# A change to a kernel

A Trainium2 kernel in raw Bass. Each change is traced through the code before it is run; then its result is given, and at the end why.

## The inputs

From the reference program:

~~~python
kernel_name = 'mk_seq_postln_d2_jaxref_r8_aa3fa8'
~~~

The reference program's inputs, by name, type and shape:

~~~text
L0_attn_x: float32 [4, 512, 128]
L0_attn_W_dkv: float32 [128, 32]
L0_attn_W_uk: float32 [32, 512]
L0_attn_W_uv: float32 [32, 512]
L0_attn_W_dq: float32 [128, 64]
L0_attn_W_uq: float32 [64, 512]
L0_attn_W_qr: float32 [64, 256]
L0_attn_W_kr: float32 [128, 32]
L0_attn_W_out: float32 [512, 128]
L0_attn_idx_wq: float32 [128, 256]
L0_attn_idx_wk: float32 [128, 64]
L0_attn_idx_w: float32 [4]
L0_attn_raw_delta: float32 [16]
L0_ffn_input_ids: int32 [2, 64]
L0_ffn_gate_w: float32 [16, 128]
L0_ffn_gate_b: float32 [16]
L0_ffn_w13: float32 [16, 128, 128]
L0_ffn_w2: float32 [16, 128, 64]
L0_ffn_w13_s: float32 [128, 128]
L0_ffn_w2_s: float32 [128, 64]
L1_attn_in_proj_w: float32 [512, 128]
L1_attn_conv_w: float32 [256, 1, 4]
L1_attn_conv_b: float32 [256]
L1_attn_x_proj_w: float32 [40, 256]
L1_attn_dt_proj_w: float32 [256, 8]
L1_attn_dt_proj_b: float32 [256]
L1_attn_A_log: float32 [256, 16]
L1_attn_D: float32 [256]
L1_attn_out_proj_w: float32 [128, 256]
L1_ffn_wg: float32 [128, 8]
L1_ffn_W: float32 [8, 128, 128]
L1_ffn_b: float32 [8, 128]
~~~

## The kernel

This version passes the check below. Parts that the changes do not touch are left out, as marked.

~~~python
from contextlib import ExitStack, contextmanager
import numpy as np
import concourse.bass as bass
from concourse import mybir
F32 = mybir.dt.float32
F16 = mybir.dt.float16
BF16 = mybir.dt.bfloat16
U32 = mybir.dt.uint32
ALU = mybir.AluOpType
ACT = mybir.ActivationFunctionType
AX = mybir.AxisListType
B, L, D = 4, 512, 128
P = 128
NT = L // P
NH, DH, DR, DC, DQ = 8, 64, 32, 32, 64
HALF = DR // 2
NIH = 4
TOPK, LW = 96, 64
NREM = TOPK - LW
NCOL = P // 4
SCALE = float(DH + DR) ** -0.5
NEG_TOP = -3.0e38
NEG = -1.0e30
NE, INTER, TOP_E = 16, 64, 4
ROUTE = 2.5
DI, DS, DCONV, DTR = 256, 16, 4, 8
# ... lines 27 to 31 left out
    def __init__(self, sem, per, unit=1, first=0):
        self.sem, self.per, self.unit, self.first, self.k = sem, per, unit, first, 0
    def up(self):
        self.k = self.k % self.per + 1
        return self.unit
    def now(self, b):
        return self.at(b, self.k)
    def at(self, b, k):
        row, ahead = b if isinstance(b, tuple) else (b, 0)
        return row * (self.per * self.unit) + (self.first + k + ahead * self.per) * self.unit
def index_width(i):
    return P * i + P - LW
def first_width(i):
    return TOPK if i == 0 else LW
def build(nc, x, w128, w64, consts, setup_c, out, at128, at64, atc, ats):
    with ExitStack() as ctx:
        def sb(name, shape, dt=F32):
            return ctx.enter_context(nc.sbuf_tensor(name, shape, dt))
        def semaphore(name):
            return ctx.enter_context(nc.semaphore(name))
        def signal(name, per, unit=1, first=0):
            s = Signal(semaphore(name), per, unit, first)
            signals[name] = s
            return s
        signals = {}
        bank = [ctx.enter_context(nc.psum_tensor(f"bank{n}", [P, 512], F32)) for n in range(8)]
# ... lines 58 to 75 left out
        def co(name):
            return piece(CO, atc, name)
        def once(name):
# ... lines 79 to 85 stand in the diff
        WQ = sb("WQ", [64, 2, 256])
        WVO = sb("WVO", [P, 2, D])
        trig = sb("trig", [P, 2, 9, HALF])
# ... lines 89 to 97 left out
        XT = sb("XT", [P, L])
        KI = sb("KI", [P, L])
        KT = sb("KT", [P, L])
# ... lines 101 to 115 stand in the diff
        SRd = sb("SRd", [P, 8, 32])
# ... lines 117 to 120 left out
        QA = sb("QA", [P, NH, 2, 32])
        QB = sb("QB", [P, NH, 2, 32])
        KD = QB[:, :, :, :].rearrange("p (n a) k c -> p n a (k c)", n=NT)
# ... lines 124 to 141 stand in the diff
        nml = sb("nml", [P, NH])
# ... lines 143 to 150 left out
        Y1 = sb("Y1", [P, NT, D])
# ... lines 152 to 164 left out
        SG = sb("SG", [P, 2, L])
# ... lines 166 to 171 left out
        U = sb("U", [P, 2, L])
# ... lines 173 to 185 left out
        mk_bf = sb("mk_bf", [P, NT, NE2], BF16)
# ... lines 187 to 198 stand in the diff
        s_load = semaphore("weights_loaded")
        s_later = semaphore("later_weights_loaded")
        set_v = Signal(semaphore("setup_vector"), SET_VEC)
        s_seta = semaphore("setup_scalar")
        s_setp = semaphore("setup_tensor")
        hold_dve, hold_pe = semaphore("hold_vector"), semaphore("hold_tensor")
        hold_pool, hold_sp = semaphore("hold_gpsimd"), semaphore("hold_sync")
# ... lines 206 to 210 left out
        vec = signal("vector_step", PER["vec"])
        vec2 = signal("vector_step_rest", PER["vec2"])
        vec_k = signal("vector_step_keys", PER["vec_k"])
        act_s = signal("scalar_step", PER["act"])
        act_k = signal("scalar_step_keys", PER["act_k"])
        act2 = signal("scalar_step_rest", PER["act2"])
# ... lines 217 to 221 left out
        kr_sp = signal("kr_logs_ready", 1)
# ... lines 223 to 229 stand in the diff
        q_ps = signal("q_in_psum", NT)
        q_sp = signal("q_logs_ready", NT)
        q_rows = signal("q_rows_ready", NT)
# ... lines 233 to 245 stand in the diff
        pr_ok = signal("picked_probs_ready", NT)
        pbd_ok = signal("picked_probs_spread", NT)
        ro_ps = signal("picked_out_in_psum", NT)
# ... lines 249 to 253 left out
        pl_ok = signal("local_probs_ready", 2 * NT)
        pt_ps = signal("local_probs_t_in_psum", 2 * NT)
        pt_sb = signal("local_probs_t_in_sbuf", 2 * NT)
# ... lines 257 to 353 left out
        @block.sync
# ... lines 355 to 370 stand in the diff
                    sp.wait_ge(ro_sb.sem, ro_sb.at(b, i + 1))
                    to = scr[i % 2].rearrange("(b x a) (h e) -> a b h x e", b=4, a=4, h=NH)
                    for a in range(4):
                        for bb in range(4):
                            p0 = 32 * a + 8 * bb
                            sp.dma_start(to[a, bb], RO[p0:p0 + 8, :, :]).then_inc(ro_st.sem, ro_st.up())
                    sp.wait_ge(ro_st.sem, ro_st.at(b, 16 * (i + 1)))
                    if i >= 1:
                        sp.wait_ge(on_ok.sem, on_ok.at(b, i))
                    sp.dma_start(RB[:, :, :].rearrange("p h e -> p (h e)"), scr[i % 2]).then_inc(rb_in.sem, rb_in.up())
# ... lines 381 to 431 left out
        def _(pe):
            mm = pe.matmul
            def turn(o, i_, k=P):
                return pe.transpose(o, i_, ident[0:k, 0:k])
# ... lines 436 to 447 left out
            def keys(b):
                pe.wait_ge(x_in.sem, x_in.at(b, 1))
                pe.sem_inc(hold_pe, 1)
                for i in range(NT):
                    m = turn(bank[0][:, i * P:(i + 1) * P], X[:, i, :])
                m.then_inc(xt_ps.sem, xt_ps.up())
                yield
# ... lines 455 to 461 stand in the diff
                pe.wait_ge(proj_sb.sem, proj_sb.at(b, 1))
                mm(bank[1][0:64, :], w("dq"), XT[:, :], start=True, stop=True).then_inc(proj_ps.sem, proj_ps.up())
# ... lines 464 to 472 left out
                pe.sem_inc(hold_pe, 1)
# ... lines 474 to 493 stand in the diff
                    yield
                    yield
                    pe.wait_ge(q_rows.sem, q_rows.at(b, i + 1))
                    pe.wait_ge(ix_relu.sem, ix_relu.at(b, 4 * i + 4))
                    pe.sem_inc(hold_pe, 1)
# ... lines 499 to 532 left out
                    def local_out(g):
# ... lines 534 to 538 left out
                        for hh in range(4):
                            h = 4 * g + hh
                            first = table[0:W0, 0, 0:DC] if i == 0 else prev_c[:, i - 1, :]
# ... lines 542 to 554 left out
                    yield
# ... lines 556 to 611 stand in the diff
                    yield
                    pe.wait_ge(pbd_ok.sem, pbd_ok.at(b, i + 1))
                    pe.sem_inc(hold_pe, 1)
# ... lines 615 to 621 stand in the diff
                yield
# ... lines 623 to 636 left out
            def rest(b, alone=False):
# ... lines 638 to 651 left out
                def second(p):
                    free = ht_ok if p < 8 else hu_ok
                    pe.wait_ge(free.sem, free.at(b, p + 1))
                    kk = P if p < 8 else 64
# ... lines 656 to 772 left out
        def _(act):
# ... lines 774 to 780 left out
            def keys(b):
                act.wait_ge(xt_ps.sem, xt_ps.at(b, 1))
                A(XT[:, :], bank[0][:, :], ACT.Copy).then_inc(xt_sb.sem, xt_sb.up())
                yield
                for k, dst in enumerate((KI[:, :], QI[:, 0, :], QI[:, 1, :], CQ[:, :])):
                    act.wait_ge(proj_ps.sem, proj_ps.at(b, k + 1))
                    src = bank[1][0:64, :] if k == 3 else bank[1 + k][:, :]
                    A(dst, src, ACT.Copy).then_inc(proj_sb.sem, proj_sb.up())
                act.wait_ge(kv_ps.sem, kv_ps.at(b, 1))
                kr = bank[0][:, 0:256].rearrange("p (n c) -> p n c", n=NT)[:, :, 32:64]
                softplus_logs(b, act_k, kr, [kr_e[:, s, :, :] for s in range(3)], kr_sp)
# ... lines 792 to 807 stand in the diff
                    softplus_logs(b, act_s, bank[0][:, 0:256], [q_e[:, s, :] for s in range(3)], q_sp)
# ... lines 809 to 814 left out
                    A(QBT[:, :, :].rearrange("p a c -> p (a c)"), bank[2][:, :], ACT.Copy).then_inc(qT_sb.sem, qT_sb.up())
                    if i == 0:
                        act.wait_ge(qT_ps.sem, qT_ps.at(b, 2))
                        A(QAT[:, :, :].rearrange("p a c -> p (a c)"), bank[3][:, :], ACT.Copy).then_inc(qT_sb.sem, qT_sb.up())
# ... lines 819 to 829 left out
                    def local_keys(g):
# ... lines 831 to 836 left out
                        A(PLT2[:, :, :].rearrange("p a c -> p (a c)"), bank[1][:, :], ACT.Copy).then_inc(pt_sb.sem, pt_sb.up())
                    local_probs(0)
                    yield
                    if i >= 1:
                        act.wait_ge(oT_ps.sem, oT_ps.at(b, i))
                        A(OT[:, :, :].rearrange("p a c -> p (a c)"), bank[4][:, 256:512], ACT.Copy).then_inc(oT_sb.sem, oT_sb.up())
                    local_keys(0)
                    local_probs(1)
# ... lines 845 to 867 stand in the diff
                    yield
                    act.wait_ge(ro_ps.sem, ro_ps.at(b, i + 1))
# ... lines 870 to 873 left out
                    A(RO[:, :, 0:DC], bank[1][:, 0:256].rearrange("p (x c) -> p x c", x=8), ACT.Copy).then_inc(ro_sb.sem, ro_sb.up())
# ... lines 875 to 999 left out
        def _(pool):
# ... lines 1001 to 1003 left out
            def tiles(b):
                pool.wait_ge(attn_done.sem, attn_done.at(b, 0))
                pool.wait_ge(x_in.sem, x_in.at(b, 1))
# ... lines 1007 to 1025 stand in the diff
                    yield
            def close(b):
# ... lines 1028 to 1059 left out
        def _(dve):
            TT, TS, STT, CP = dve.tensor_tensor, dve.tensor_scalar, dve.scalar_tensor_tensor, dve.tensor_copy
            def keys(b):
# ... lines 1063 to 1070 left out
                CP(table[:, :, 0:DC], kv[:, :, 0:DC])
                CP(prev_c[:, :, :], bank[0][0:64, 288:384].rearrange("p (n c) -> p n c", n=3))
# ... lines 1073 to 1080 stand in the diff
                               trig[:, s, 0:NT, :], ALU.mult)
                m.then_inc(vec_k.sem, vec_k.up())
                dve.wait_ge(vec_k.sem, vec_k.now(b))
                for k in range(2):
# ... lines 1085 to 1100 stand in the diff
                TT(mj[:, :], ml[:, :], RB[:, :, 32], ALU.max).then_inc(vec.sem, vec.up())
                dve.wait_ge(vec.sem, vec.now(b))
                TT(dm[:, 0, :], ml[:, :], mj[:, :], ALU.subtract)
                TT(dm[:, 1, :], RB[:, :, 32], mj[:, :], ALU.subtract).then_inc(dm_ok.sem, dm_ok.up())
                dve.wait_ge(dm_ok.sem, dm_ok.now(b))
            def merge_b(b, i):
# ... lines 1107 to 1109 left out
                TT(den[:, 1, :], RB[:, :, 33], em[:, 1, :], ALU.mult).then_inc(vec.sem, vec.up())
                dve.wait_ge(vec.sem, vec.now(b))
# ... lines 1112 to 1123 left out
            def merge_c(b, i):
                dve.wait_ge(at_ps.sem, at_ps.at(b, i + 1))
                dve.wait_ge(x_copied.sem, x_copied.at(b, 1))
                TT(Y1[:, i, :], bank[4][:, 0:P], Y1[:, i, :], ALU.add).then_inc(at_used.sem, at_used.up())
            def tiles(b):
                def rotate(dst, src, n, cos, sin, tc, tsn, done):
                    for s, tmp in ((cos, tc), (sin, tsn)):
                        m = TT(tmp.rearrange("p n (k c) -> p n k c", k=2), src.rearrange("p n (k c) -> p n k c", k=2),
                               s.unsqueeze(1).unsqueeze(1).to_broadcast([P, n, 2, HALF]), ALU.mult)
                    m.then_inc(vec.sem, vec.up())
                    dve.wait_ge(vec.sem, vec.now(b))
# ... lines 1135 to 1143 stand in the diff
                    for h in range(1, NIH):
                        dve.wait_ge(ix_relu.sem, ix_relu.at(b, 4 * i + h + 1))
                        STT(out=score[:, 0, 0:Wi], in0=relu_s[:, h, 0:Wi], scalar=w("idxw")[:, h:h + 1],
                                 in1=score[:, 0, 0:Wi], op0=ALU.mult, op1=ALU.add).then_inc(ix_used.sem, ix_used.up())
                        dve.wait_ge(ix_used.sem, ix_used.now(b))
                    lo = 0 if i == 0 else Wi - P
# ... lines 1150 to 1156 stand in the diff
                    dve.wait_ge(vec.sem, vec.now(b))
                    CP(QA[:, :, 0, :], bank[0][:, 256:512].rearrange("p (h c) -> p h c", h=NH))
                    CP(QB[:, :, 0, :], bank[0][:, 256:512].rearrange("p (h c) -> p h c", h=NH))
# ... lines 1160 to 1176 stand in the diff
                            m = dve.tensor_reduce(ml[:, 4 * g + k:4 * g + k + 3:2],
                                                  bank[2 + k][:, :].rearrange("p (h c) -> p h c", h=2)[:, :, c0:224],
                                                  AX.X, ALU.max)
                        m.then_inc(vec.sem, vec.up())
                        dve.wait_ge(vec.sem, vec.now(b))
# ... lines 1182 to 1241 stand in the diff
                    sp_ = bank[0][:, 0:256].rearrange("p (x j) -> p x j", x=8)
                    if i == 0:
                        TT(SR[:, :, :], sp_, co("rmask"), ALU.add).then_inc(vec.sem, vec.up())
                        dve.wait_ge(vec.sem, vec.now(b))
# ... lines 1246 to 1248 left out
                    dve.tensor_reduce(RO[:, :, 32], sp_, AX.X, ALU.max).then_inc(vec.sem, vec.up())
                    dve.wait_ge(vec.sem, vec.now(b))
                    TT(SRd[:, :, :], sp_, RO[:, :, 32:33].to_broadcast([P, 8, 32]), ALU.subtract).then_inc(sr_d.sem, sr_d.up())
# ... lines 1252 to 1292 left out
            def rest(b, alone=False):
# ... lines 1294 to 1360 left out
                for j in range(2):
# ... lines 1362 to 1365 left out
                    for k in range(1, DCONV):
                        done = cv_ok if k == DCONV - 1 else vec2
# ... lines 1368 to 1516 left out
            dve.memset(ones_bf[:, :], 1.0)
# ... lines 1518 to 1524 stand in the diff
            CP(WQ[:, 0, :], wh("qr"))
            dve.wait_ge(s_seta, 2)
            TS(Aneg[:, :, :], Aneg[:, :, :], -1.0, None, ALU.mult).then_inc(set_v.sem, set_v.up())
            dve.wait_ge(set_v.sem, set_v.k)
            TS(dl[:, 1, :], dl[:, 0, :], 1.0, None, ALU.add).then_inc(set_v.sem, set_v.up())
            dve.wait_ge(set_v.sem, set_v.k)
            dve.reciprocal(dl[:, 2, :], dl[:, 1, :]).then_inc(set_v.sem, set_v.up())
            dve.wait_ge(set_v.sem, set_v.k)
            TS(dl[:, 3, :], dl[:, 2, :], -2.0 * np.pi, np.pi, ALU.mult, ALU.add).then_inc(set_v.sem, set_v.up())
            dve.wait_ge(set_v.sem, set_v.k)
# ... lines 1535 to 1544 left out
            TS(dl[:, 7, :], dl[:, 4, :], -1.0, None, ALU.mult).then_inc(set_v.sem, set_v.up())
            dve.wait_ge(set_v.sem, set_v.k)
# ... lines 1547 to 1551 left out
            TT(trig[:, 1, :, :], once("sinb"), cd, ALU.mult)
            TT(trig_t[:, 1, :, :], once("cosb"), sd, ALU.mult).then_inc(set_v.sem, set_v.up())
            dve.wait_ge(set_v.sem, set_v.k)
# ... lines 1555 to 1569 stand in the diff
    where, cols, off = {}, [], 0
    for name, a in pieces.items():
        a = np.asarray(a)
# ... lines 1573 to 1579 left out
def constants():
# ... lines 1581 to 1583 left out
    pos = np.zeros((P, 9), np.float32)
# ... lines 1585 to 1593 left out
    w192 = np.arange(192)[None, :] - 64
    lm[:, 1, 32:224][(w192 <= p) & (w192 >= p - (LW - 1))] = 0
    a, bb, xx, j = (np.arange(P) // 32)[:, None, None], (np.arange(P) // 8 % 4)[:, None, None], \
# ... lines 1597 to 1608 stand in the diff
    from concourse.bass_utils import run_bass_kernel_spmd as _run
    a = {k: np.asarray(v) for k, v in inputs.items()}
# ... lines 1611 to 1629 left out
    w64, at64 = pack({
        "qr": g("W_qr"), "uqT": g("W_uq").reshape(DQ, NH, DH).transpose(2, 1, 0),
        "ukT": g("W_uk").reshape(DC, NH, DH).transpose(2, 1, 0), "uvT": g("W_uv").reshape(DC, NH, DH).transpose(2, 1, 0),
# ... lines 1633 to 1639 stand in the diff
    nc = _bacc.Bacc("TRN2", target_bir_lowering=False, num_devices=1)
    aps = [nc.dram_tensor(k, v.shape, mybir.dt.from_np(v.dtype), kind="ExternalInput").ap() for k, v in arrays.items()]
    o = nc.dram_tensor("out", (B, L, D), F32, kind="ExternalOutput").ap()
# ... lines 1643 to 1646 left out
~~~

## The check

Each version is built for the chip and then run in the instruction-level simulator with its race detector on. The run must end, and the outputs must be finite and agree with the reference within bounds. A version can fail by a data race, a semaphore race, a deadlock, NaN or inf, wrong values, a read of memory that it has not written, or a refusal by the build. The simulator fills memory that was never written with NaN and refuses most reads of bytes that still belong to an earlier tile.

## Change 1, to the kernel above

~~~diff
--- before.py
+++ after.py
@@ -79,7 +79,6 @@
             return piece(CS, ats, name)
         ident = co("ident")
         ident_bf = sb("ident_bf", [P, P], BF16)
-        ident_h = sb("ident_h", [P, P], F16)
         tri_bf = sb("tri_bf", [P, P], BF16)
         ones_bf = sb("ones_bf", [P, P], BF16)
         lmask_bf = sb("lmask_bf", [P, 2, 224], BF16)
@@ -101,15 +100,15 @@
         QI = sb("QI", [P, 2, L])
         CQ = sb("CQ", [64, L])
         table = sb("table", [P, NT, 64])
-        tparts = sb("tparts", [P, NT, 3, 64], BF16)
+        T64 = XT[0:64, :]
+        RR = sb("RR", [64, NREM, 64])
         prev_c = sb("prev_c", [64, 3, DC])
         relu_s = sb("relu_s", [P, NIH, 448])
         score = sb("score", [P, 2, 448])
-        tres = score[:, :, :].rearrange("p a c -> p (a c)")[:, 0:512].rearrange("p (s n c) -> p s n c", s=2, n=NT)
         top = sb("top", [P, NREM])
         idx = sb("idx", [P, NREM], U32)
         idxT = sb("idxT", [P, NCOL], U32)
-        idxh = sb("idxh", [P, NCOL], F16)
+        rowT = sb("rowT", [P, 2, NCOL], U32)
         q_e = sb("q_e", [P, 3, 256])
         kr_e = q_e[:, :, 0:NT * DR].rearrange("p s (n c) -> p s n c", n=NT)
         SR = sb("SR", [P, 8, 32])
@@ -124,18 +123,14 @@
         QBT = sb("QBT", [P, 4, P])
         QT = sb("QT", [P, NH, 2, NCOL])
         QBD = sb("QBD", [P, NCOL, 2, 4, NH])
-        ib = sb("ib", [P, 2, 4 * P], F16)
-        onehot = sb("onehot", [P, 2, NT, 4 * P], BF16)
-        QAT = onehot[:, 1, :, :].rearrange("p n c -> p (n c)").bitcast(F32)[:, 0:4 * P].rearrange("p (a c) -> p a c", a=4)
-        G = sb("G", [P, NCOL, 64])
-        g_c = sb("g_c", [P, 8, DR])
-        g_s = sb("g_s", [P, 2, 8, DR])
-        GR = sb("GR", [P, 8, DR])
-        GT = sb("GT", [P, 2, NCOL, 32])
+        QAT = sb("QAT", [P, 4, P])
+        G = sb("G", [P, 2, NCOL, 64])
+        GT = sb("GT", [P, NCOL, 2, 32])
+        stage = GT[:, :, :, :].rearrange("p (a t) k c -> p a (t k c)", a=4)
         PBD = sb("PBD", [P, 8, 4, 4, NH])
         RO = sb("RO", [P, 8, 34])
         RB = sb("RB", [P, NH, 34])
-        PL = relu_s[:, 0:2, :].rearrange("p a (b c) -> p (a b) c", b=2)
+        PL = sb("PL", [P, 4, 224])
         PLT1 = sb("PLT1", [TOPK, 4, P])
         PLT2 = sb("PLT2", [P, 4, P])
         ml = sb("ml", [P, NH])
@@ -187,12 +182,13 @@
         keep = sb("keep", [P, NT, NE2])
         gate = sb("gate", [P, NT, NE2])
         csum = sb("csum", [P, NE2])
-        SG_turn = (SG, G[:, 0:2 * L // 64, :].rearrange("p (k n) c -> p k (n c)", k=2))
+        SG_turn = (SG, G[:, 0, 0:2 * L // 64, :].rearrange("p (k n) c -> p k (n c)", k=2))
         HT_turn = (HT[:, :], KI[:, :])
         gated = big[:, 0, :, :].rearrange("p j (e d) -> p (j e) d", e=4)
         gsum = big[:, 1, 0, 0:D]
         GTs = CT[0:NE2, :]
         OUT = CV[:, :, :].rearrange("p j t -> p (j t)")[:, 0:NT * D].rearrange("p (n d) -> p n d", n=NT)
+        key_rows = nc.dram_tensor("key_rows", [L * NREM, 64], F32, kind="Internal").ap()
         scr = nc.dram_tensor("rows_bounce", [2, P, NH * 34], F32, kind="Internal").ap()
         comb_rows = nc.dram_tensor("comb_rows", [NE, L], F32, kind="Internal").ap()
         bc_rows = nc.dram_tensor("bc_rows", [2 * DS, L], F32, kind="Internal").ap()
@@ -223,7 +219,12 @@
         kv_in = signal("kv_dup_ready", 1)
         kt_ps = signal("kt_in_psum", 1)
         kt_sb = signal("kt_in_sbuf", 1)
-        parts_ok = signal("table_parts_ready", 1)
+        table_ok = signal("table_ready", 1)
+        tt_ps = signal("table_t_in_psum", 1)
+        tt_sb = signal("table_t_in_sbuf", 1)
+        tr_ps = signal("turned_rows_in_psum", 4 * NT)
+        tr_sb = signal("turned_rows_in_sbuf", 4 * NT)
+        tr_st = signal("turned_rows_stored", NT, 16)
         ix_ps = signal("index_scores_in_psum", 4 * NT)
         ix_relu = signal("index_relu_ready", 4 * NT)
         ix_used = signal("index_relu_used", 4 * NT)
@@ -233,13 +234,7 @@
         qT_ps = signal("qt_in_psum", NT + 1)
         qT_sb = signal("qt_in_sbuf", NT + 1)
         idx_ok = signal("idx_columns_ready", NT)
-        ib_ps = signal("idx_spread_in_psum", 8 * NT)
-        ib_sb = signal("idx_spread_in_sbuf", 8 * NT)
-        oh_ok = signal("onehot_round_ready", 8 * NT)
-        g_round = signal("rows_round_in_psum", 8 * NT)
-        g_sb = signal("rows_in_sbuf", 4 * NT)
-        g_sin = signal("rows_sin_ready", 4 * NT)
-        g_rot = signal("rows_turned", 4 * NT)
+        g_in = [signal(f"picked_rows_{c}_landed", 8 * NT, 16) for c in range(4)]
         gt_ok = signal("picked_keys_ready", NT)
         sr_ps = signal("picked_scores_in_psum", NT)
         sr_d = signal("picked_scores_shifted", NT)
@@ -355,16 +350,26 @@
         def _(sp):
             def load(b):
                 sp.dma_start(X[:, :, :], x[b].rearrange("(n p) d -> p n d", p=P)).then_inc(x_in.sem, x_in.up())
+            def store_turned(b, kt):
+                sp.wait_ge(tr_sb.sem, tr_sb.at(b, 4 * kt + 4))
+                sp.dma_start(key_rows.rearrange("(n p j) c -> n p (j c)", n=NT, p=P)[kt],
+                             GT[:, :, :, :].rearrange("p t k c -> p (t k c)")).then_inc(tr_st.sem, tr_st.up())
             def keys(b):
                 for _ in range(KEY_PHASES):
                     yield
             def tiles(b, last=False):
+                store_turned(b, 0)
                 if not last:
                     sp.wait_ge(x_copied.sem, x_copied.at(b, 1))
                     sp.sem_inc(hold_sp, 1)
                     load(b + 1)
-                for i in range(NT):
-                    for _ in range(TILE_PHASES - 1):
+                yield
+                for i in range(NT):
+                    for _ in range(6):
+                        yield
+                    if i + 1 < NT:
+                        store_turned(b, i + 1)
+                    for _ in range(TILE_PHASES - 7):
                         yield
                     if i == 0:
                         sp.wait_ge(attn_done.sem, attn_done.at(b, 0))
@@ -455,7 +460,6 @@
                 pe.wait_ge(xt_sb.sem, xt_sb.at(b, 1))
                 if isinstance(b, tuple):
                     pe.wait_ge(ro_sb.sem, ro_sb.at(b[0], NT))
-                    pe.wait_ge(g_sb.sem, g_sb.at(b[0], 4 * NT))
                 mm(bank[1][:, :], w("wk2"), XT[:, :], start=True, stop=True).then_inc(proj_ps.sem, proj_ps.up())
                 mm(bank[2][:, :], w("wq")[:, 0:P], XT[:, :], start=True, stop=True).then_inc(proj_ps.sem, proj_ps.up())
                 mm(bank[3][:, :], w("wq")[:, P:2 * P], XT[:, :], start=True, stop=True).then_inc(proj_ps.sem, proj_ps.up())
@@ -474,20 +478,36 @@
                 for i in range(NT):
                     m = turn(bank[1][:, i * P:(i + 1) * P], KD[:, i, :, :].rearrange("p a c -> p (a c)"))
                 m.then_inc(kt_ps.sem, kt_ps.up())
-                yield
+                for i in range(NT):
+                    m = turn(bank[2][0:64, i * P:(i + 1) * P], table[:, i, :])
+                m.then_inc(tt_ps.sem, tt_ps.up())
+                yield
+            def turned_rows(b, kt):
+                pe.wait_ge(tt_sb.sem, tt_sb.at(b, 1))
+                if kt == 0:
+                    pe.wait_ge(kt_sb.sem, kt_sb.at(b, 1))
+                for a in range(4):
+                    if a >= 2:
+                        pe.wait_ge(tr_sb.sem, tr_sb.at(b, 4 * kt + a - 1))
+                    mm(bank[2 + a % 2][:, :], T64[:, kt * P:(kt + 1) * P],
+                       RR[:, 8 * a:8 * a + 8, :].rearrange("p j c -> p (j c)"), start=True, stop=True).then_inc(tr_ps.sem, tr_ps.up())
+            def index_scores(b, i):
+                Wi = index_width(i)
+                for h in range(NIH):
+                    if h >= 2:
+                        pe.wait_ge(tr_sb.sem, tr_sb.at(b, 4 * i + h + 1))
+                    o = 64 * (h % 2)
+                    mm(bank[h][:, 0:Wi], QI[o:o + 64, h // 2, i * P:(i + 1) * P], KI[o:o + 64, 0:Wi],
+                                  start=True, stop=True).then_inc(ix_ps.sem, ix_ps.up())
             def tiles(b):
+                turned_rows(b, 0)
+                index_scores(b, 0)
+                yield
                 for i in range(NT):
                     Wi, W0 = index_width(i), first_width(i)
                     c0 = 96 - W0
-                    if i == 0:
-                        pe.wait_ge(kt_sb.sem, kt_sb.at(b, 1))
-                    else:
+                    if i >= 1:
                         pe.wait_ge(ro_sb.sem, ro_sb.at(b, i))
-                        pe.wait_ge(g_sb.sem, g_sb.at(b, 4 * i))
-                    for h in range(NIH):
-                        o = 64 * (h % 2)
-                        mm(bank[h][:, 0:Wi], QI[o:o + 64, h // 2, i * P:(i + 1) * P], KI[o:o + 64, 0:Wi],
-                                      start=True, stop=True).then_inc(ix_ps.sem, ix_ps.up())
                     pe.wait_ge(ix_relu.sem, ix_relu.at(b, 4 * i + 1))
                     mm(bank[0][:, :], CQ[:, i * P:(i + 1) * P], WQ[:, :, :].rearrange("p a c -> p (a c)"),
                                  start=True, stop=True).then_inc(q_ps.sem, q_ps.up())
@@ -556,56 +576,24 @@
                     local_out(0)
                     local_turn(1)
                     yield
-                    def spread(r):
-                        if r < 2:
-                            pe.wait_ge(pt_sb.sem, pt_sb.at(b, 2 * i + 2))
-                            pe.wait_ge(idx_ok.sem, idx_ok.at(b, i + 1))
-                        else:
-                            pe.wait_ge(ib_sb.sem, ib_sb.at(b, 8 * i + r - 1))
-                        for q in range(4):
-                            t = 4 * r + q
-                            m = mm(bank[r % 2][:, q * P:(q + 1) * P], idxh[:, t:t + 1].to_broadcast([P, P]),
-                                   ident_h[:, :], start=True, stop=True)
-                        m.then_inc(ib_ps.sem, ib_ps.up())
-                    def pick(r):
-                        c = r // 2
-                        pe.wait_ge(oh_ok.sem, oh_ok.at(b, 8 * i + r + 1))
-                        if r % 2 == 0:
-                            if c >= 2:
-                                pe.wait_ge(g_sb.sem, g_sb.at(b, 4 * i + c - 1))
-                            else:
-                                pe.wait_ge(pl_ok.sem, pl_ok.at(b, 2 * i + 2))
-                        for q in range(4):
-                            for kt in range(i + 1):
-                                kk = 64 if kt == i else P
-                                for part in range(3):
-                                    m = mm(bank[2 + c % 2][:, (4 * (r % 2) + q) * 64:(4 * (r % 2) + q + 1) * 64],
-                                           onehot[0:kk, r % 2, kt, q * P:(q + 1) * P],
-                                           tparts[0:kk, kt, part, :], start=(kt == 0 and part == 0),
-                                           stop=(kt == i and part == 2))
-                        m.then_inc(g_round.sem, g_round.up())
-                    spread(0)
                     local_out(1)
-                    spread(1)
-                    yield
-                    if i == 0:
-                        pe.wait_ge(parts_ok.sem, parts_ok.at(b, 1))
-                    for c in range(4):
-                        pick(2 * c)
-                        if c < 3:
-                            spread(2 * c + 2)
-                        pick(2 * c + 1)
-                        if c < 3:
-                            spread(2 * c + 3)
-                        yield
+                    if i + 1 < NT:
+                        turned_rows(b, i + 1)
+                        index_scores(b, i + 1)
+                    yield
+                    yield
+                    yield
+                    yield
+                    yield
                     pe.wait_ge(gt_ok.sem, gt_ok.at(b, i + 1))
-                    pe.wait_ge(ib_sb.sem, ib_sb.at(b, 8 * i + 8))
+                    if i + 1 < NT:
+                        pe.wait_ge(ix_relu.sem, ix_relu.at(b, 4 * i + 8))
                     pe.sem_inc(hold_pe, 1)
                     for t in range(NCOL):
                         xx, a = t // 4, t % 4
                         for kind in range(2):
                             m = mm(bank[0][32 * a:32 * a + 32, 32 * xx:32 * xx + 32],
-                                   QBD[:, t, kind, :, :].rearrange("p b h -> p (b h)"), GT[:, kind, t, :],
+                                   QBD[:, t, kind, :, :].rearrange("p b h -> p (b h)"), GT[:, t, kind, :],
                                    start=(kind == 0), stop=(kind == 1))
                     m.then_inc(sr_ps.sem, sr_ps.up())
                     yield
@@ -615,7 +603,7 @@
                     for t in range(NCOL):
                         xx, a = t // 4, t % 4
                         m = mm(bank[1][32 * a:32 * a + 32, 32 * xx:32 * xx + 32],
-                               PBD[:, xx, a, :, :].rearrange("p b h -> p (b h)"), G[:, t, 0:DC], start=True, stop=True)
+                               PBD[:, xx, a, :, :].rearrange("p b h -> p (b h)"), G[:, i % 2, t, 0:DC], start=True, stop=True)
                     m.then_inc(ro_ps.sem, ro_ps.up())
                     yield
             def merges(b):
@@ -792,16 +780,29 @@
                 yield
                 act.wait_ge(kt_ps.sem, kt_ps.at(b, 1))
                 A(KT[:, :], bank[1][:, :], ACT.Copy).then_inc(kt_sb.sem, kt_sb.up())
-                yield
+                act.wait_ge(tt_ps.sem, tt_ps.at(b, 1))
+                A(T64, bank[2][0:64, :], ACT.Copy).then_inc(tt_sb.sem, tt_sb.up())
+                yield
+            def turned_rows(b, kt):
+                for a in range(4):
+                    act.wait_ge(tr_ps.sem, tr_ps.at(b, 4 * kt + a + 1))
+                    if kt >= 1:
+                        act.wait_ge(tr_st.sem, tr_st.at(b, kt))
+                    A(stage[:, a, :], bank[2 + a % 2][:, :], ACT.Copy).then_inc(tr_sb.sem, tr_sb.up())
+            def index_relu(b, i):
+                Wi = index_width(i)
+                for h in range(NIH):
+                    act.wait_ge(ix_ps.sem, ix_ps.at(b, 4 * i + h + 1))
+                    if i >= 1:
+                        act.wait_ge(ix_used.sem, ix_used.at(b, 4 * i + h - 3))
+                    A(relu_s[:, h, 0:Wi], bank[h][:, 0:Wi], ACT.Relu).then_inc(ix_relu.sem, ix_relu.up())
             def tiles(b):
-                for i in range(NT):
-                    Wi, W0 = index_width(i), first_width(i)
+                turned_rows(b, 0)
+                index_relu(b, 0)
+                yield
+                for i in range(NT):
+                    W0 = first_width(i)
                     c0 = 96 - W0
-                    for h in range(NIH):
-                        act.wait_ge(ix_ps.sem, ix_ps.at(b, 4 * i + h + 1))
-                        if i >= 1:
-                            act.wait_ge(ix_used.sem, ix_used.at(b, 4 * i + h - 3))
-                        A(relu_s[:, h, 0:Wi], bank[h][:, 0:Wi], ACT.Relu).then_inc(ix_relu.sem, ix_relu.up())
                     act.wait_ge(q_ps.sem, q_ps.at(b, i + 1))
                     if i >= 1:
                         act.wait_ge(q_rows.sem, q_rows.at(b, i))
@@ -845,23 +846,14 @@
                     yield
                     local_keys(1)
                     yield
-                    def spread(r):
-                        act.wait_ge(ib_ps.sem, ib_ps.at(b, 8 * i + r + 1))
-                        if r >= 2:
-                            act.wait_ge(oh_ok.sem, oh_ok.at(b, 8 * i + r - 1))
-                        A(ib[:, r % 2, :], bank[r % 2][:, :], ACT.Copy).then_inc(ib_sb.sem, ib_sb.up())
-                    spread(0)
-                    spread(1)
-                    yield
-                    for c in range(4):
-                        if c < 3:
-                            spread(2 * c + 2)
-                            spread(2 * c + 3)
-                        act.wait_ge(g_round.sem, g_round.at(b, 8 * i + 2 * c + 2))
-                        if i >= 1 and c == 0:
-                            act.wait_ge(ro_ps.sem, ro_ps.at(b, i))
-                        A(G[:, 8 * c:8 * c + 8, :].rearrange("p a c -> p (a c)"), bank[2 + c % 2][:, :], ACT.Copy).then_inc(g_sb.sem, g_sb.up())
-                        yield
+                    if i + 1 < NT:
+                        turned_rows(b, i + 1)
+                        index_relu(b, i + 1)
+                    yield
+                    yield
+                    yield
+                    yield
+                    yield
                     yield
                     act.wait_ge(sr_d.sem, sr_d.at(b, i + 1))
                     A(PR[:, :, :], SRd[:, :, :], ACT.Exp, scale=SCALE).then_inc(pr_ok.sem, pr_ok.up())
@@ -1007,19 +999,25 @@
                 pool.wait_ge(xt_ps.sem, xt_ps.at(b, 1))
                 pool.sem_inc(hold_pool, 1)
                 pool.tensor_copy(Y1[:, :, :], X[:, :, :]).then_inc(x_copied.sem, x_copied.up())
-                for i in range(NT):
-                    for _ in range(7):
+                def gather(i, c):
+                    pool.wait_ge(idx_ok.sem, idx_ok.at(b, i + 1))
+                    pool.wait_ge(tr_st.sem, tr_st.at(b, i + 1))
+                    if i >= 2:
+                        pool.wait_ge(ro_ps.sem, ro_ps.at(b, i - 1))
+                    for t in range(8 * c, 8 * c + 8):
+                        pool.indirect_dma_start(out=G[:, i % 2, t, :], out_offset=None, in_=key_rows[:, :],
+                                                in_offset=bass.IndirectOffsetOnAxis(ap=rowT[:, i % 2, t:t + 1], axis=0)).then_inc(g_in[c].sem, g_in[c].up())
+                for c in range(4):
+                    gather(0, c)
+                yield
+                for i in range(NT):
+                    for _ in range(9):
                         yield
                     for c in range(4):
-                        pool.wait_ge(g_sb.sem, g_sb.at(b, 4 * i + c + 1))
-                        if 4 * i + c >= 2:
-                            pool.wait_ge(g_rot.sem, g_rot.at(b, 4 * i + c - 1))
-                        sn = trig[:, 1, 8, :].unsqueeze(1).to_broadcast([P, 8, HALF])
-                        part = G[:, 8 * c:8 * c + 8, :]
-                        pool.tensor_tensor(g_s[:, c % 2, :, 0:HALF], part[:, :, DC:DC + HALF], sn, ALU.mult)
-                        pool.tensor_tensor(g_s[:, c % 2, :, HALF:DR], part[:, :, DC + HALF:64], sn, ALU.mult).then_inc(g_sin.sem, g_sin.up())
+                        if i + 1 < NT:
+                            gather(i + 1, c)
                         yield
-                    for _ in range(TILE_PHASES - 11):
+                    for _ in range(TILE_PHASES - 13):
                         yield
             def merges(b):
                 for _ in range(MERGE_PHASES):
@@ -1073,8 +1071,8 @@
                 for k in range(2):
                     CP(KD[:, :, k, 0:DC], kv[:, :, 0:DC])
                 STT(out=table[:, :, DC:64], in0=kv[:, :, DC:64], scalar=0.0, in1=kr_e[:, 2, :, :],
-                         op0=ALU.max, op1=ALU.add).then_inc(vec_k.sem, vec_k.up())
-                dve.wait_ge(vec_k.sem, vec_k.now(b))
+                         op0=ALU.max, op1=ALU.add).then_inc(table_ok.sem, table_ok.up())
+                dve.wait_ge(table_ok.sem, table_ok.now(b))
                 for s in range(2):
                     for hf in range(2):
                         m = TT(krot[:, s, :, HALF * hf:HALF * hf + HALF], table[:, :, DC + HALF * hf:DC + HALF * hf + HALF],
@@ -1085,16 +1083,6 @@
                     TT(KD[:, :, k, DC:DC + HALF], krot[:, 0, :, 0:HALF], krot[:, 1, :, HALF:DR], ALU.subtract)
                     m = TT(KD[:, :, k, DC + HALF:64], krot[:, 0, :, HALF:DR], krot[:, 1, :, 0:HALF], ALU.add)
                 m.then_inc(kv_in.sem, kv_in.up())
-                CP(tparts[:, :, 0, :], table[:, :, :]).then_inc(vec_k.sem, vec_k.up())
-                dve.wait_ge(vec_k.sem, vec_k.now(b))
-                TT(tres[:, 0, :, :], table[:, :, :], tparts[:, :, 0, :], ALU.subtract).then_inc(vec_k.sem, vec_k.up())
-                dve.wait_ge(vec_k.sem, vec_k.now(b))
-                CP(tparts[:, :, 1, :], tres[:, 0, :, :]).then_inc(vec_k.sem, vec_k.up())
-                dve.wait_ge(vec_k.sem, vec_k.now(b))
-                TT(tres[:, 1, :, :], tres[:, 0, :, :], tparts[:, :, 1, :], ALU.subtract).then_inc(vec_k.sem, vec_k.up())
-                dve.wait_ge(vec_k.sem, vec_k.now(b))
-                CP(tparts[:, :, 2, :], tres[:, 1, :, :]).then_inc(parts_ok.sem, parts_ok.up())
-                dve.wait_ge(parts_ok.sem, parts_ok.now(b))
                 yield
             def merge_a(b, i):
                 dve.wait_ge(rb_in.sem, rb_in.at(b, i + 1))
@@ -1135,9 +1123,8 @@
                     TT(dst[:, :, 0:HALF], tc[:, :, 0:HALF], tsn[:, :, HALF:DR], ALU.subtract)
                     TT(dst[:, :, HALF:DR], tc[:, :, HALF:DR], tsn[:, :, 0:HALF], ALU.add).then_inc(done.sem, done.up())
                     dve.wait_ge(done.sem, done.now(b))
-                for i in range(NT):
-                    Wi, W0 = index_width(i), first_width(i)
-                    c0 = 96 - W0
+                def index_sum(i):
+                    Wi = index_width(i)
                     dve.wait_ge(ix_relu.sem, ix_relu.at(b, 4 * i + 1))
                     TS(score[:, 0, 0:Wi], relu_s[:, 0, 0:Wi], w("idxw")[:, 0:1], None, ALU.mult).then_inc(ix_used.sem, ix_used.up())
                     dve.wait_ge(ix_used.sem, ix_used.now(b))
@@ -1150,7 +1137,31 @@
                     mask = co("top0") if i == 0 else co("top1")
                     TT(score[:, 0, lo:Wi], score[:, 0, lo:Wi], mask, ALU.add).then_inc(vec.sem, vec.up())
                     dve.wait_ge(vec.sem, vec.now(b))
-                    yield
+                def top8(i, r):
+                    Wi = index_width(i)
+                    cur, nxt = score[:, r % 2, 0:Wi], score[:, (r + 1) % 2, 0:Wi]
+                    dve.sem_inc(hold_dve, 1)
+                    dve.max(top[:, 8 * r:8 * r + 8], cur).then_inc(vec.sem, vec.up())
+                    dve.wait_ge(vec.sem, vec.now(b))
+                    dve.sem_inc(hold_dve, 1)
+                    m = dve.max_index(idx[:, 8 * r:8 * r + 8], top[:, 8 * r:8 * r + 8], cur)
+                    if r < 3:
+                        m = dve.match_replace(nxt, top[:, 8 * r:8 * r + 8], cur, NEG_TOP)
+                    m.then_inc(vec.sem, vec.up())
+                    dve.wait_ge(vec.sem, vec.now(b))
+                def row_numbers(i):
+                    dve.transpose(idxT[:, :], idx[:, :]).then_inc(vec.sem, vec.up())
+                    dve.wait_ge(vec.sem, vec.now(b))
+                    TS(rowT[:, i % 2, :], idxT[:, :], float(NREM), co("rank"), ALU.mult, ALU.add).then_inc(idx_ok.sem, idx_ok.up())
+                    dve.wait_ge(idx_ok.sem, idx_ok.now(b))
+                index_sum(0)
+                for r in range(4):
+                    top8(0, r)
+                row_numbers(0)
+                yield
+                for i in range(NT):
+                    W0 = first_width(i)
+                    c0 = 96 - W0
                     dve.wait_ge(q_sp.sem, q_sp.at(b, i + 1))
                     STT(out=muq[:, :, :].rearrange("p h c -> p (h c)"), in0=bank[0][:, 0:256], scalar=0.0,
                              in1=q_e[:, 2, :], op0=ALU.max, op1=ALU.add).then_inc(vec.sem, vec.up())
@@ -1160,17 +1171,6 @@
                     rotate(QA[:, :, 1, :], muq[:, :, :], NH, trig[:, 0, i, :], trig[:, 1, i, :], qr_c[:, :, :], qr_s[:, :, :], vec)
                     rotate(QB[:, :, 1, :], muq[:, :, :], NH, trig[:, 0, 4 + i, :], trig[:, 1, 4 + i, :], qr_c[:, :, :], qr_s[:, :, :], q_rows)
                     yield
-                    def top8(r):
-                        cur, nxt = score[:, r % 2, 0:Wi], score[:, (r + 1) % 2, 0:Wi]
-                        dve.sem_inc(hold_dve, 1)
-                        dve.max(top[:, 8 * r:8 * r + 8], cur).then_inc(vec.sem, vec.up())
-                        dve.wait_ge(vec.sem, vec.now(b))
-                        dve.sem_inc(hold_dve, 1)
-                        m = dve.max_index(idx[:, 8 * r:8 * r + 8], top[:, 8 * r:8 * r + 8], cur)
-                        if r < 3:
-                            m = dve.match_replace(nxt, top[:, 8 * r:8 * r + 8], cur, NEG_TOP)
-                        m.then_inc(vec.sem, vec.up())
-                        dve.wait_ge(vec.sem, vec.now(b))
                     def local_max(g):
                         dve.wait_ge(sl_ps.sem, sl_ps.at(b, 2 * i + g + 1))
                         for k in range(2):
@@ -1182,60 +1182,43 @@
                         TS(nml[:, 4 * g:4 * g + 4], ml[:, 4 * g:4 * g + 4], -SCALE, None, ALU.mult).then_inc(ml_ok.sem, ml_ok.up())
                     if i >= 1:
                         merge_a(b, i - 1)
-                    top8(0)
-                    if i >= 1:
                         merge_b(b, i - 1)
                     yield
                     local_max(0)
-                    top8(1)
-                    top8(2)
-                    yield
-                    top8(3)
-                    dve.transpose(idxT[:, :], idx[:, :]).then_inc(vec.sem, vec.up())
+                    yield
+                    local_max(1)
+                    dve.transpose(QT[:, :, :, :], QA[:, :, :, :]).then_inc(vec.sem, vec.up())
                     dve.wait_ge(vec.sem, vec.now(b))
-                    CP(idxh[:, :], idxT[:, :]).then_inc(idx_ok.sem, idx_ok.up())
-                    dve.wait_ge(idx_ok.sem, idx_ok.now(b))
-                    local_max(1)
+                    yield
                     if i >= 1:
                         merge_c(b, i - 1)
-                    yield
-                    yield
-                    dve.transpose(QT[:, :, :, :], QA[:, :, :, :]).then_inc(vec.sem, vec.up())
-                    dve.wait_ge(vec.sem, vec.now(b))
                     for bb in range(4):
                         m = CP(QBD[32 * bb:32 * bb + 32, :, :, bb, :].rearrange("p t k h -> p k h t"),
                                QT[32 * bb:32 * bb + 32, :, :, :].rearrange("p h k t -> p k h t"))
                     yield
-                    def onehots(r):
-                        dve.wait_ge(ib_sb.sem, ib_sb.at(b, 8 * i + r + 1))
-                        if 8 * i + r >= 2:
-                            dve.wait_ge(g_round.sem, g_round.at(b, 8 * i + r - 1))
-                        for kt in range(i + 1):
-                            kk = 64 if kt == i else P
-                            m = TS(onehot[0:kk, r % 2, kt, :], ib[0:kk, r % 2, :], co("pos")[0:kk, kt:kt + 1], None,
-                                   ALU.is_equal)
-                        m.then_inc(oh_ok.sem, oh_ok.up())
+                    if i + 1 < NT:
+                        index_sum(i + 1)
+                    yield
+                    if i + 1 < NT:
+                        top8(i + 1, 0)
+                        top8(i + 1, 1)
+                    yield
+                    if i + 1 < NT:
+                        top8(i + 1, 2)
+                        top8(i + 1, 3)
+                        row_numbers(i + 1)
+                    yield
                     def turned(c):
-                        dve.wait_ge(g_sb.sem, g_sb.at(b, 4 * i + c + 1))
-                        part = G[:, 8 * c:8 * c + 8, :]
-                        TT(g_c[:, :, :].rearrange("p x (k c) -> p x k c", k=2),
-                                part[:, :, DC:64].rearrange("p x (k c) -> p x k c", k=2),
-                                trig[:, 0, 8, :].unsqueeze(1).unsqueeze(1).to_broadcast([P, 8, 2, HALF]), ALU.mult).then_inc(vec.sem, vec.up())
-                        dve.wait_ge(vec.sem, vec.now(b))
-                        dve.wait_ge(g_sin.sem, g_sin.at(b, 4 * i + c + 1))
-                        TT(GR[:, :, 0:HALF], g_c[:, :, 0:HALF], g_s[:, c % 2, :, HALF:DR], ALU.subtract)
-                        TT(GR[:, :, HALF:DR], g_c[:, :, HALF:DR], g_s[:, c % 2, :, 0:HALF], ALU.add).then_inc(g_rot.sem, g_rot.up())
-                        dve.wait_ge(g_rot.sem, g_rot.now(b))
-                        dve.transpose(GT[:, 0, 8 * c:8 * c + 8, :], part[:, :, 0:DC])
+                        dve.wait_ge(g_in[c].sem, g_in[c].at(b, 8 * i + 8))
                         done = gt_ok if c == 3 else vec
-                        dve.transpose(GT[:, 1, 8 * c:8 * c + 8, :], GR[:, :, :]).then_inc(done.sem, done.up())
+                        dve.transpose(GT[:, 8 * c:8 * c + 8, :, :], G[:, i % 2, 8 * c:8 * c + 8, :]).then_inc(done.sem, done.up())
                         dve.wait_ge(done.sem, done.now(b))
-                    for c in range(4):
-                        onehots(2 * c)
-                        onehots(2 * c + 1)
-                        if c >= 1:
-                            turned(c - 1)
-                        yield
+                    if i + 1 < NT:
+                        dve.wait_ge(tr_st.sem, tr_st.at(b, i + 2))
+                    turned(0)
+                    turned(1)
+                    yield
+                    turned(2)
                     turned(3)
                     yield
                     dve.wait_ge(sr_ps.sem, sr_ps.at(b, i + 1))
@@ -1518,7 +1501,7 @@
             dve.memset(cum_bf[:, :], 0.0)
             dve.wait_ge(s_load, 64)
             CP(ident_bf[:, :], ident)
-            CP(ident_h[:, :], ident)
+            dve.memset(RR[:, :, :], 0.0)
             CP(tri_bf[:, :], once("tri"))
             CP(lmask_bf[:, :, :], once("lmask"))
             TS(dtb2[:, :], w("dtb"), 2.0, None, ALU.mult)
@@ -1555,15 +1538,32 @@
             TT(trig[:, 0, :, :], trig[:, 0, :, :], trig_t[:, 0, :, :], ALU.subtract)
             TT(trig[:, 1, :, :], trig[:, 1, :, :], trig_t[:, 1, :, :], ALU.add).then_inc(set_v.sem, set_v.up())
             dve.wait_ge(set_v.sem, set_v.k)
+            rank_trig = Y1[:, :, :].rearrange("p n d -> p (n d)")[:, 0:64].rearrange("p (s k c) -> p s k c", s=2, k=2)
+            rank_turn = Y1[:, :, :].rearrange("p n d -> p (n d)")[:, 64:128].rearrange("p (s j) -> p s j", s=2)
+            swapped = U[32:64, :, :].rearrange("p a c -> p (a c)").rearrange("p (j c) -> p j c", j=NREM)
+            for k in range(2):
+                m = CP(rank_trig[:, :, k, :], trig[:, :, 8, :])
+            m.then_inc(set_v.sem, set_v.up())
+            dve.wait_ge(set_v.sem, set_v.k)
+            dve.transpose(rank_turn, rank_trig).then_inc(set_v.sem, set_v.up())
+            dve.wait_ge(set_v.sem, set_v.k)
+            CP(RR[0:32, :, 0:32], co("ident")[0:32, 0:32].unsqueeze(1).to_broadcast([32, NREM, 32]))
+            TT(RR[32:64, :, 32:64], rank_turn[32:64, 0, :].unsqueeze(2).to_broadcast([32, NREM, 32]),
+               co("ident")[32:64, 32:64].unsqueeze(1).to_broadcast([32, NREM, 32]), ALU.mult)
+            TT(swapped, rank_turn[32:64, 1, :].unsqueeze(2).to_broadcast([32, NREM, 32]),
+               once("swap")[32:64, :].unsqueeze(1).to_broadcast([32, NREM, 32]), ALU.mult).then_inc(set_v.sem, set_v.up())
+            dve.wait_ge(set_v.sem, set_v.k)
+            TT(RR[32:64, :, 32:64], RR[32:64, :, 32:64], swapped, ALU.add).then_inc(set_v.sem, set_v.up())
+            dve.wait_ge(set_v.sem, set_v.k)
             assert set_v.k == SET_VEC
             dve.sem_inc(attn_done.sem, 1)
             dve.sem_inc(rest_done.sem, 1)
             rows_loop(keys, tiles, merges, close, rest, dve.Fori)
         for name, s in signals.items():
             assert s.k == s.per, f"{name} rises {s.k} times in a batch row, not {s.per}"
-PER = {"vec": 129, "vec2": 54, "vec_k": 6, "act": 8, "act2": 33, "act_k": 2}
+PER = {"vec": 113, "vec2": 54, "vec_k": 1, "act": 8, "act2": 33, "act_k": 2}
 SET_SIN = 5
-SET_VEC = 9
+SET_VEC = 13
 KEY_PHASES, TILE_PHASES, MERGE_PHASES = 3, 14, 2
 ROUTE_PHASES, EXPERT_PHASES, NORM_PHASES, SCAN_IN_PHASES, SCAN_OUT_PHASES, TOP1_PHASES = 2, 19, 1, 9, 1, 10
 def pack(pieces, rows):
@@ -1597,12 +1597,16 @@
         np.arange(8)[None, :, None], np.arange(32)[None, None, :]
     t = 32 * bb + 4 * xx + a
     f = np.float32
+    swap = np.zeros((P, 32), f)
+    for k in range(HALF):
+        swap[k::32, k + HALF] = 1
+        swap[k + HALF::32, k] = -1
     return {
         "ident": np.eye(P, dtype=f), "tri": (p < c).astype(f), "lmask": lm,
         "top0": np.where(c[:, 0:64] <= p - 64, 0, NEG_TOP).astype(f), "top1": np.where(c <= p, 0, NEG_TOP).astype(f),
         "rmask": np.where(j <= t - LW, 0, NEG).astype(f),
         "cosb": np.cos(ang).astype(f), "sinb": np.sin(ang).astype(f),
-        "pos": (p + P * np.arange(NT)[None, :]).astype(f), "iota": np.broadcast_to(np.arange(NE), (P, NE)).astype(f),
+        "rank": (p % 32).astype(f), "swap": swap, "iota": np.broadcast_to(np.arange(NE), (P, NE)).astype(f),
     }
 def kernel(**inputs):
     import concourse.bacc as _bacc
@@ -1633,7 +1637,7 @@
         "out": g("W_out").reshape(NH, DH, D).transpose(1, 0, 2),
     }, 64)
     every = constants()
-    first = ("tri", "lmask", "cosb", "sinb")
+    first = ("tri", "lmask", "cosb", "sinb", "swap")
     consts, atc = pack({k: v for k, v in every.items() if k not in first}, P)
     setup_c, ats = pack({k: every[k] for k in first}, P)
     arrays = {"x": np.ascontiguousarray(g("x")), "w128": w128, "w64": w64, "consts": consts, "setup_c": setup_c}
~~~

### Trace

1. The diff in order.
   - Buffers: drops `ident_h`, `tparts`, `tres`, `idxh`, `ib`, `onehot`, `g_c`, `g_s`, `GR`. Adds `T64` (in `XT`), `RR`, `rowT`, own `QAT` and `PL`, a two-slot `G`, `stage` (in `GT`), DRAM `key_rows`.
   - Signals: adds `table_ok`, `tt_*`, `tr_*`, four `g_in`; drops `parts_ok`, `ib_*`, `oh_ok`, `g_round`, `g_sb`, `g_sin`, `g_rot`.
   - SP: `store_turned`.
   - PE: table transposes, `turned_rows` (banks 2, 3), `index_scores` a tile ahead (banks 0-3).
   - ACT: the matching copies.
   - Pool: 32 indirect gathers per tile.
   - DVE: index sum, top-8 and row numbers a tile ahead; `GT` transposed from `G`.
   - Setup: `RR` built; constants `rank`, `swap`; `PER`, `SET_VEC`.

2. Counts. `turned` gave four `g_c` plus three `done` increments to `vec`; now three. 129 - 4*4 = 113 holds. `vec_k` loses the STT and four parts steps: 6 - 5 = 1. Setup adds four increments: 9 + 4 = 13. `tr_sb` rises 16 and `tr_st` 4 times a row. Each `g_in[c]` rises 8 per tile, 32 per row, equal to `8 * NT`. No assert trips on these.

3. Is the rotation table right? Old: low = lo·cos - hi·sin, high = hi·cos + lo·sin. `swap[k + HALF::32, k] = -1` puts -sin at input hi, output lo; `swap[k::32, k + HALF] = 1` puts +sin at input lo, output hi. The 32-block transpose places rank j's angle in column j of partitions 32-63. `rowT = idx*32 + p%32`, and `idxT[32q+j, t] = idx[32q+t, j]`, so partition rank is j. DRAM row (n·128+p)·32+j matches the stage order `(t k c)`: block a holds j = 8a..8a+7, 64 values each. The largest number is under 16384, exact in fp32. The numbers agree with the old algebra.

4. Setup operands. All three `RR`/`swapped` operations on the rope half start at partition 32, so the Vector engine's two-input quadrant rule is kept. `rank_turn` is waited before use, and `memset(RR)` precedes several waited steps. `Y1` is next written by Pool after `attn_done`, raised after this code. Whether `CS` aliases another buffer is in left-out lines.

5. PSUM banks 2 and 3. Could `turned_rows(b, i+1)` overwrite local scores still being read? It follows `local_out(1)`, which consumes the second group's probabilities; those come from ACT after its reads of banks 2, 3, and ACT follows DVE's maxima through `ml_ok`. The waits inside `local_out` are left out, but its operands need them. For a = 2, 3 the wait is `tr_sb` 4kt+1, 4kt+2, the copy that frees each bank. `index_scores` h = 2, 3 waits 4i+3, 4i+4, again the right copies. The picked scores use bank 0 after `ix_relu.at(b, 4 * i + 8)`, covering banks 0 and 1 for the ahead scores. Next row's key work is behind `ro_sb` NT and `gt_ok`.

6. `GT` has two uses. Tile 0: ACT fills it for kt = 1, SP stores it, DVE waits `tr_st.at(b, i + 2)` = 2 stores (32 counts) before `turned(0)`. In tile 1 ACT refills for kt = 2 only after PE's `tr_ps`, which follows PE's scores of tile 0. At i = 3 there is no staging. Across rows the same PE order holds. This use is ordered.

7. `relu_s` and `score`: ACT for tile 1 waits `ix_used` 1, 2, 3, 4, the DVE uses of tile 0. `PL` no longer lives there. Ordered. `rowT[:, i%2]` for tile 2 is written in tile 1, after tile 0's `g_in` waits. `G[0]` for tile 2 waits `ro_ps` 1, the reads of tile 0; tiles 0 and 1 of a new row follow PE order through `idx_ok`.

8. Can the engines block each other? Sequence in tile 0: PE turned rows, ACT copy, SP store, DVE top-8, Pool gather, DVE `turned`. Pool's gather(1) needs `idx_ok` 2 and `tr_st` 2, both produced without it. DVE's `turned(0)` needs gather(0), issued before the loop. No cycle appears. DVE prints ten yields before its score wait where it had twelve, while Pool still counts 14; `rows_loop` is left out, so its effect is not shown.

9. `g_in[c]`, by hand in row 0. gather(0, c) issues 8 DMAs on `g_in[c]`, raising it to 128. DVE in tile 0 waits `g_in[c].at(b, 8)` = 128 inside `turned(c)`. When may gather(1, c) issue? Its waits are `idx_ok` 2 and `tr_st` 2; `i >= 2` is false. DVE raises `idx_ok` 2 in `row_numbers(1)`, which is before `turned(0)` in DVE's own order. So gather(1, c) can be in flight while DVE still waits for 128, and nothing made Pool wait for gather(0, c) to land.

10. Do later tiles close it? gather(2) adds `ro_ps.at(b, 1)`, the output of tile 0, which proves gather(0) landed but not gather(1). DVE waits for gather(1) at 256 in tile 1 after `row_numbers(2)` released gather(2). gather(3) against gather(2)'s threshold 384 is the same. The nine Pool yields place code in a stream and are no wait.

11. Does issue on one Pool queue order the landings? The Trainium skill, "DMA: Bandwidth & Descriptors", says up to 16 engines finish independently, nothing orders DMAs across them, and two DMAs in flight on one semaphore let early completions of the later fill the earlier's count. So 128 can be seven and a part landings of gather(0) plus part of gather(1). The four-way split by c separates chunks within a tile, not successive tiles.

12. `key_rows`. gather(1) may overlap the store of kt = 2, since that store waits no `g_in`. Real rows differ: gather(1) indexes below 192·32 = 6144 and the store starts at 256·32 = 8192. A checker reading `in_=key_rows[:, :]` as the whole tensor would call this a data race; by actual addresses it is none.

13. Weighing. Steps 2-8 close on printed lines apart from the phase driver, what `CS` aliases and the waits inside `local_out`. The fault of steps 9-11 is structural, first arises at gather(0)/gather(1), and precedes the possible DRAM overlap of step 12. The forecast is a semaphore race on `picked_rows_c_landed`. The remaining doubt is that gather(0) normally lands early, so a checker judging only observed timing could accept it.

Verdict before the run: it fails with a semaphore race (chance of passing: 30 in 100).

### Result

The version failed with a semaphore race.

~~~text
SemaphoreRace: Pool (I-7366) increments semaphore 144:picked_rows_0_landed from 128 to 144 and is not ordered after DVE (I-9516)'s wait for it >= 128, which can be met by Pool (I-7262) (incremented it to 16), Pool (I-7265) (incremented it to 32), Pool (I-7268) (incremented it to 48), Pool (I-7271) (incremented it to 64), Pool (I-7274) (incremented it to 80), Pool (I-7277) (incremented it to 96), Pool (I-7280) (incremented it to 112), Pool (I-7283) (incremented it to 128) and also by Pool (I-7265) (incremented it to 32), Pool (I-7268) (incremented it to 48), Pool (I-7271) (incremented it to 64), Pool (I-7274) (incremented it to 80), Pool (I-7277) (incremented it to 96), Pool (I-7280) (incremented it to 112), Pool (I-7283) (incremented it to 128) and this update: on hardware the wait may pass after either.
~~~

## Trying a fix

Steps 9 to 11 found this fault: Pool's I-7366 is the first increment of gather(1, 0), taking semaphore 144 from 128 to 144, with nothing ordering it after DVE's I-9516 or the eight landings up to 128. A repair must order each gather after one; a Pool wait does so.

~~~diff
--- before.py
+++ after.py
@@ -1003,4 +1003,6 @@
                     pool.wait_ge(idx_ok.sem, idx_ok.at(b, i + 1))
                     pool.wait_ge(tr_st.sem, tr_st.at(b, i + 1))
+                    if i >= 1:
+                        pool.wait_ge(g_in[c].sem, g_in[c].at(b, 8 * i))
                     if i >= 2:
                         pool.wait_ge(ro_ps.sem, ro_ps.at(b, i - 1))
~~~

Each later increment now follows all the landings that DVE's threshold counts, and at a new row `idx_ok` already puts gather(0) behind DVE's waits. No count changes, and the awaited gathers were issued earlier by Pool, so no cycle arises. What remains is a hidden fault: a whole-tensor reading of `key_rows`, though gather(0) beside the store of kt = 1 drew no message, or a left-out use of `G`. A pass is likelier than not. Chance of passing: 77 in 100.

The patched version deadlocked.

~~~text
DeadlockException: Deadlock detected!
simulate(): machine quiescent with 12 timeline(s) still parked — deadlock:
  Core 0: DVE waits for PE, PE waits for DVE.
  The program has branches, so an instruction said to be still to come may never run.
  Core 0: DVE is stuck at I-10386 (TensorReduce, kernel.py:1179): local_scores_in_psum (Sem157) is 9 and must be >= 10. PE I-1771 (Matmult, kernel.py:537) adds 1 on each pass of its loop, and PE is stuck in that loop at I-1780; 15 more instructions would add to it.
  Core 0: PE is stuck at I-1780 (Matmult, kernel.py:658): gate_used (Sem184) is 0 and must be >= 1. DVE I-10407 (TensorTensor, kernel.py:1328) would add 1, but comes 7 instructions after I-10386, where DVE is stuck; 26 more instructions would add to it.
[cut]
~~~

### A second try, on top of the first

The first fault is gone; another now shows. The message, cut at its end, has DVE at I-10386 needing `local_scores_in_psum` at 10, the second group of tile 0 in the second row, while PE stands before it in interleaved code, needing `gate_used`, which DVE's I-10407 raises afterwards. Change 1 cut DVE's tile loop from twelve yields before the `sr_ps` wait to ten, with `TILE_PHASES` still 14, and moved `local_max(1)` from phase 4 to 3. The left-out driver likely pairs phases. A repair can restore both phases: a yield before the `q_sp` wait puts local maxima back in 3 and 4 and row numbers in 8, ahead of Pool's nine yields; another before `turned(0)` returns `sr_ps` to phase 12. `merge_c` goes before its yield, keeping phase 4.

~~~diff
--- before.py
+++ after.py
@@ -1165,4 +1165,5 @@
                     W0 = first_width(i)
                     c0 = 96 - W0
+                    yield
                     dve.wait_ge(q_sp.sem, q_sp.at(b, i + 1))
                     STT(out=muq[:, :, :].rearrange("p h c -> p (h c)"), in0=bank[0][:, 0:256], scalar=0.0,
@@ -1192,7 +1193,7 @@
                     dve.transpose(QT[:, :, :, :], QA[:, :, :, :]).then_inc(vec.sem, vec.up())
                     dve.wait_ge(vec.sem, vec.now(b))
-                    yield
                     if i >= 1:
                         merge_c(b, i - 1)
+                    yield
                     for bb in range(4):
                         m = CP(QBD[32 * bb:32 * bb + 32, :, :, bb, :].rearrange("p t k h -> p k h t"),
@@ -1210,4 +1211,5 @@
                         top8(i + 1, 3)
                         row_numbers(i + 1)
+                    yield
                     yield
                     def turned(c):
~~~

DVE again has fourteen phases per tile, so its local maxima, merge and picked scores meet PE and ACT where the passing version had them, and `index_sum` falls in phase 6 with their ahead work. No signal count or buffer changes. The risks are the left-out driver and a race or deadlock between the ahead work and the interleaved rest, which the stop in the second row hid. Chance of passing: 77 in 100.

The patched version passed the check.

The run confirms both patches together; no run tested a yield or the `merge_c` move alone, and the patched version was not run on a chip. The Pool wait cures the race and gives up the overlap of one chunk's gathers for successive tiles. The first try's "must order each gather after one" is false: a semaphore per `G` slot also serves. The second try inferred the left-out driver's pairing; the pass agrees with it.

## Why change 1 failed

A wait for a count is safe only from increments ordered after it or after the landings it counts. The Trainium skill, "DMA: Bandwidth & Descriptors", gives the reason: DMAs finish independently. Before the change ACT raised `g_sb` in its own order. A chip could transpose rows of `G` that have not landed (not run).

The second fault's rule: engines that interleave two programs must meet shared signals in compatible phases.

The trace in hindsight. The forecast was right, by the real cause. Steps 9 and 11 decided it.

Step 10 is false in "which proves gather(0) landed". `ro_ps` 1 follows DVE's waits for 128, the very waits that gather(1)'s increments can help meet, so it proves only that they passed. Step 7's closing of `rowT` by "after tile 0's `g_in` waits" leans on the same weak waits. With the Pool wait of the patched version both hold.

Step 8 counted ten yields against twelve, yet wrote "No cycle appears". That is false: once the race was gone, DVE and PE blocked each other in the second row, and the patched version puts the two yields back. The doubt in step 13 is settled: the checker does not go by observed timing. Step 12's overlap was never reported, and the patched version passed with `in_=key_rows[:, :]` unchanged.

To carry over. When a change issues a tile's gathers ahead of the wait for the previous tile's, check that the two tiles' DMAs do not share a semaphore, unless the later ones are ordered after that wait or after the landings that it counts. When it moves work between phases, recount every engine's yields against the phase total, and see in which phase each shared signal is raised and awaited.
